# A change to a kernel

A Trainium2 kernel in raw Bass. Each change is traced through the code before it is run; then its result is given, and at the end why.

## The inputs

From the reference program:

~~~python
kernel_name = 'mk_cond_seq_d1_seqx_r8_391b67'
~~~

The reference program's inputs, by name, type and shape:

~~~text
x: float32 [128, 32, 128]
cond_1024: float32 [128, 128]
L0_cond_W_ada: float32 [128, 768]
L0_cond_b_ada: float32 [768]
L0_cond_Wq: float32 [128, 128]
L0_cond_bq: float32 [128]
L0_cond_Wk: float32 [128, 128]
L0_cond_bk: float32 [128]
L0_cond_Wv: float32 [128, 128]
L0_cond_bv: float32 [128]
L0_cond_Wo: float32 [128, 128]
L0_cond_bo: float32 [128]
L0_cond_W1: float32 [128, 512]
L0_cond_b1: float32 [512]
L0_cond_W2: float32 [512, 128]
L0_cond_b2: float32 [128]
~~~

## The kernel

This version passes the check below. Parts that the changes do not touch are left out, as marked.

~~~python
from contextlib import ExitStack
import concourse.bass as bass
from concourse import mybir
F32 = mybir.dt.float32
ALU = mybir.AluOpType
ACT = mybir.ActivationFunctionType
AX = mybir.AxisListType
class Step:
    def __init__(self, pair, parity):
        self.pair, self.parity = pair, parity
        self.t = pair * 2 + parity
    def plus(self, d):
        parity = (self.parity + d) % 2
        return Step(self.pair + (self.parity + d - parity) // 2, parity)
def dit_block(nc, x, cond, W_ada, b_ada, Wq, bq, Wk, bk, Wv, bv, Wo, bo, W1, b1, W2, b2, out):
    B, N, D = x.shape
    P = 128
    HD = 8
    H = D // HD
    Q4 = 4
    HQ = H // Q4
    FF = W1.shape[1]
    FC = FF // P
    GROUPS = B // Q4
    SB = 4
    T = SB * P
    NS = GROUPS // SB
    BS = SB * Q4
# ... lines 29 to 35 stand in the diff
        def sb(name, shape):
            return ctx.enter_context(nc.sbuf_tensor(name, shape, F32))
        def pb(name):
            return ctx.enter_context(nc.psum_tensor(name, [P, T], F32))
        def sem(name):
            return ctx.enter_context(nc.semaphore(name))
        x_sb = sb("x_sb", [P, NS * T])
        wada_sb = sb("wada_sb", [P, 6 * D])
        cond_sb = sb("cond_sb", [B, D])
        condT = sb("condT", [D, B])
# ... lines 46 to 54 stand in the diff
        bn = sb("bn", [P, GROUPS, 6])
        mean = [sb(f"mean{i}", [P, GROUPS]) for i in (1, 2)]
        rstd = [sb(f"rstd{i}", [P, GROUPS]) for i in (1, 2)]
        ln_dif, ln_m2, ln_sq, ln_var = (sb(n, [P, GROUPS]) for n in ("ln_dif", "ln_m2", "ln_sq", "ln_var"))
# ... lines 59 to 65 stand in the diff
        vexp = [sb(f"vexp{i}", [P, BS, Q4, HQ, VW]) for i in range(2)]
        smax = [sb(f"smax{i}", [P, H]) for i in range(2)]
        sdif = [sb(f"sdif{i}", [P, H * N]) for i in range(2)]
        prob = [sb(f"prob{i}", [P, H * N]) for i in range(2)]
        probT = [sb(f"probT{i}", [P, H * N]) for i in range(2)]
        rsum = [sb(f"rsum{i}", [P, H]) for i in range(2)]
        attn = [sb(f"attn{i}", [P, SB, D]) for i in range(2)]
        attnT = sb("attnT", [P, T])
        zT = sb("zT", [D, T])
        hid = sb("hid", [P, FC, T])
        ps_s = [pb("ps_s0"), pb("ps_s1")]
# ... lines 77 to 89 stand in the diff
        (q_ps, k_ps, v_ps, q_ready, k_ready, v_ready, vx_ready, vexp_ready) = map(sem, (
            "q_ps", "k_ps", "v_ps", "q_ready", "k_ready", "v_ready", "vx_ready", "vexp_ready"))
        kexp_in = [sem(f"kexp_in{i}") for i in range(2)]
        (s_ps, max_ready, dif_ready, prob_ready, probT_ps, probT_ready, o_ps, rsum_ready, attn_ready) = map(sem, (
            "s_ps", "max_ready", "dif_ready", "prob_ready", "probT_ps", "probT_ready", "o_ps", "rsum_ready",
            "attn_ready"))
        (attnT_ps, attnT_ready, wo_ps, z_ready, zT_ps, x2_ready) = map(sem, (
            "attnT_ps", "attnT_ready", "wo_ps", "z_ready", "zT_ps", "x2_ready"))
        (ff_ps, hid_ready, w2_ps, z2_ready, z2T_ps, y_ready, y_out) = map(sem, (
            "ff_ps", "hid_ready", "w2_ps", "z2_ready", "z2T_ps", "y_ready", "y_out"))
        def tokens(t):
            return x_sb[:, bass.ds(t * T, T)]
        def ada(r, t):
            return adaT[:, r, bass.ds(t * BS, BS)].unsqueeze(2).to_broadcast([D, BS, N])
        def per_batch(ap):
            return ap.rearrange("p (b q) -> p b q", q=N)
        def per_group(stat, t):
            return stat[:, bass.ds(t * SB, SB)].unsqueeze(2).to_broadcast([P, SB, D])
        SHIFT1, SCALE1, GATE1, SHIFT2, SCALE2, GATE2 = range(6)
        block = ctx.enter_context(nc.Block())
        def both_phases_loop(eng, body):
            body(Step(0, 0), True, False)
            with eng.Fori(0, (NS - 2) // 2) as i:
                body(Step(i, 1), False, False)
                body(Step(i + 1, 0), False, False)
# ... lines 115 to 142 stand in the diff
            with sp.Fori(0, NS) as t:
                sp.wait_ge(y_ready, t + 1 + FREE)
                sp.dma_start(out[bass.ds(t * BS, BS)].rearrange("(g b) q d -> (b q) g d", g=SB),
                             tokens(t).rearrange("p (g d) -> p g d", g=SB)).then_inc(y_out, 16)
# ... lines 147 to 169 stand in the diff
                nc.gpsimd.tensor_tensor(xn3, x3, per_group(mean[ln], s.t), ALU.subtract).then_inc(xn_sub, 1)
                pool.wait_ge(xn_sub, s.t + 1 + n)
                pool.wait_ge(consts_ready, 1)
                nc.gpsimd.tensor_tensor(xn3, xn3, per_group(rstd[ln], s.t), ALU.mult).then_inc(xn_ready, 1)
            def shift(s, ln):
                n = ln * NS
                pool.wait_ge(h_scaled, s.t + 1 + n)
                pool.wait_ge(consts_ready, 1)
                h = per_batch(hT[s.parity][:, :])
                nc.gpsimd.tensor_tensor(h, h, ada(SHIFT2 if ln else SHIFT1, s.t), ALU.add).then_inc(h_ready, 1)
# ... lines 180 to 192 stand in the diff
            for p in range(2):
# ... lines 194 to 231 stand in the diff
        def _(pe):
            for done in (attnT_ps, wo_ps, zT_ps, w2_ps, z2T_ps):
# ... lines 234 to 240 stand in the diff
                last.then_inc(xnT_ps, 1)
            def project(s, w, bank, done):
                nc.tensor.matmul(bank[:, :], w[:, :], hT[s.parity][:, :], start=True, stop=True).then_inc(done, 1)
            def scores(s, j):
                for b in range(Q4):
                    q = slice(j * P + b * N, j * P + (b + 1) * N)
                    last = nc.tensor.matmul(ps_s[j % 2][b * N:(b + 1) * N, :], qT[s.parity][:, q],
                                            kexp[s.parity][:, :, q], start=True, stop=True)
                last.then_inc(s_ps, 1)
            def prob_transposes(j):
                for g in range(HQ):
                    c = slice(g * P, (g + 1) * P)
                    last = nc.tensor.transpose(ps_p[j % 2][:, c], prob[j % 2][:, c], ident[:, :])
                last.then_inc(probT_ps, 1)
            def values(s, j):
                for b in range(Q4):
                    for g in range(HQ):
                        o = g * Q4 * VW
                        last = nc.tensor.matmul(ps_o[j % 2][b * N:(b + 1) * N, o:o + Q4 * VW],
                                                probT[j % 2][:, g * P + b * N:g * P + (b + 1) * N],
# ... lines 261 to 276 stand in the diff
            project(Step(0, 0), wq_sb, ps_m[0], q_ps)
# ... lines 278 to 298 stand in the diff
                        else:
                            pe.wait_ge(x2_ready, s.t - 1 + FREE)
                        xn_transposes(s.plus(1), 0)
                    if j == 1 and not final:
                        pe.wait_ge(h_scaled, s.t + 2)
                        project(s.plus(1), wq_sb, ps_m[0], q_ps)
                    if j == 2 and not final:
                        pe.wait_ge(q_ready, s.t + 2)
# ... lines 307 to 323 stand in the diff
                            pe.wait_ge(k_ready, 1)
# ... lines 325 to 331 stand in the diff
            def attn_transposes(s, k_read):
                pe.wait_ge(attn_ready, s.t * SB + SB)
                pe.wait_ge(k_ready, k_read)
                for j in range(SB):
                    last = nc.tensor.transpose(ps_m[1][:, j * P:(j + 1) * P], attn[s.parity][:, j, :], ident[:, :])
                last.then_inc(attnT_ps, 1)
            def out_project(s):
                pe.wait_ge(attnT_ready, s.t + 1)
                nc.tensor.matmul(ps_m[1][:, :], wo_sb[:, :], attnT[:, :], start=True, stop=True).then_inc(wo_ps, 1)
            def branch_transposes(s, v_read):
                pe.wait_ge(v_ready, v_read)
                pe.wait_ge(z_ready, s.t + 1 + FREE)
# ... lines 344 to 390 stand in the diff
        def _(act):
            act.dma_start(wada_sb[:, :], W_ada).then_inc(w_ada_in, 16)
            act.dma_start(cond_sb[:, :], cond).then_inc(w_ada_in, 16)
            for dst, src in ((wk_sb, Wk), (wq_sb, Wq), (wv_in, Wv)):
                act.dma_start(dst[:, :], src).then_inc(w_qkv_in, 16)
            act.dma_start(wo_sb[:, :], Wo).then_inc(w_late_in, 16)
# ... lines 397 to 417 stand in the diff
                if not early:
                    act.wait_ge(o_ps, s.t * SB - SB)
                rows = slice(h4 * N, (h4 + 1) * N)
                nc.scalar.activation(vexp[s.parity][rows, :, h4, :, 0:HD],
                                     vx[rows, :].rearrange("k (b g d) -> k b g d", b=BS, g=HQ),
# ... lines 423 to 428 stand in the diff
            def take_probT(n, j, early=False):
                act.wait_ge(probT_ps, n + 1)
# ... lines 431 to 449 stand in the diff
                    if j == 1 and not final:
# ... lines 451 to 478 stand in the diff
            steps = [0]
            def ln_link(instruction):
                steps[0] += 1
                instruction.then_inc(ln_step, 1)
                dve.wait_ge(ln_step, steps[0])
            def group_stats(t, j):
                nc.vector.bn_stats(bn[:, bass.ds(t * SB + j, 1), :],
                                   x_sb[:, bass.ds(t * T + j * D, D)]).then_inc(bn_done, 1)
            def combine(ln, c0, c1):
                c = slice(c0, c1)
                me, m2e, mo, m2o = (bn[:, c, i] for i in (1, 2, 4, 5))
                nc.vector.tensor_tensor(mean[ln][:, c], me, mo, ALU.add).then_inc(ln_step, 1)
                nc.vector.tensor_tensor(ln_dif[:, c], me, mo, ALU.subtract).then_inc(ln_step, 1)
                steps[0] += 2
                ln_link(nc.vector.tensor_tensor(ln_m2[:, c], m2e, m2o, ALU.add))
                nc.vector.tensor_scalar(mean[ln][:, c], mean[ln][:, c], 0.5, None, ALU.mult).then_inc(ln_step, 1)
                nc.vector.scalar_tensor_tensor(ln_sq[:, c], ln_dif[:, c], 0.25, ln_dif[:, c], ALU.mult,
                                               ALU.mult).then_inc(ln_step, 1)
                steps[0] += 2
                ln_link(nc.vector.tensor_scalar(ln_m2[:, c], ln_m2[:, c], 1.0 / D, EPS, ALU.mult, ALU.add))
                nc.vector.tensor_tensor(ln_var[:, c], ln_m2[:, c], ln_sq[:, c], ALU.add).then_inc(ln_ready, 1)
# ... lines 500 to 515 stand in the diff
                dve.wait_ge(s_ps, n + 1)
                if not early:
                    dve.wait_ge(dif_ready, n - 1)
                nc.vector.tensor_reduce(smax[j % 2][:, :], heads, axis=AX.X, op=ALU.max).then_inc(max_ready, 1)
                dve.wait_ge(max_ready, n + 1)
                if not early:
                    dve.wait_ge(prob_ready, n - 1)
                nc.vector.tensor_tensor(sdif[j % 2][:, :].rearrange("p (h k) -> p h k", h=H), heads,
                                        smax[j % 2][:, :].unsqueeze(2).to_broadcast([P, H, N]),
                                        ALU.subtract).then_inc(dif_ready, 1)
            def normalize_heads(s, j, n, early):
                heads = ps_o[j % 2][:, 0:H * VW].rearrange("p (h w) -> p h w", w=VW)
                dve.wait_ge(o_ps, n + 1)
                if not early:
                    dve.wait_ge(attn_ready, n - 1)
                nc.vector.reciprocal(rsum[j % 2][:, :].unsqueeze(2), heads[:, :, HD:VW]).then_inc(rsum_ready, 1)
                dve.wait_ge(rsum_ready, n + 1)
                if j == 0 and not early:
                    dve.wait_ge(attnT_ps, s.t - 1 + FREE)
                nc.vector.tensor_tensor(attn[s.parity][:, j, :].rearrange("p (h d) -> p h d", d=HD),
                                        heads[:, :, 0:HD], rsum[j % 2][:, :].unsqueeze(2).to_broadcast([P, H, HD]),
                                        ALU.mult).then_inc(attn_ready, 1)
            def gate(s, r, bias, bank, ps_done, zT_read, done):
                dve.wait_ge(ps_done, s.t + 1 + FREE)
                dve.wait_ge(zT_read, s.t + FREE)
                nc.vector.scalar_tensor_tensor(per_batch(zT[:, :]), per_batch(bank[:, :]), biasT[:, bias:bias + 1],
                                               ada(r, s.t), ALU.add, ALU.mult).then_inc(done, 1)
# ... lines 543 to 621 stand in the diff
_INS = ['x', 'cond_1024', 'L0_cond_W_ada', 'L0_cond_b_ada', 'L0_cond_Wq', 'L0_cond_bq', 'L0_cond_Wk', 'L0_cond_bk',
        'L0_cond_Wv', 'L0_cond_bv', 'L0_cond_Wo', 'L0_cond_bo', 'L0_cond_W1', 'L0_cond_b1', 'L0_cond_W2',
        'L0_cond_b2']
def kernel(**inputs):
# ... lines 626 to 640 left out
~~~

## The check

Each version is built for the chip and then run in the instruction-level simulator with its race detector on. The run must end, and the outputs must be finite and agree with the reference within bounds. A version can fail by a data race, a semaphore race, a deadlock, NaN or inf, wrong values, a read of memory that it has not written, or a refusal by the build. The simulator fills memory that was never written with NaN and refuses most reads of bytes that still belong to an earlier tile.

## Change 1, to the kernel above

~~~diff
--- before.py
+++ after.py
@@ -29,7 +29,7 @@
     VW = HD + 1
     EPS = 1e-05
     SCALE = float(1.0 / (HD ** 0.5))
-    KINC = 16 * H
+    KINC = 16 * HQ
     FREE = 1
     assert N == 32 and D == P and B % (Q4 * SB) == 0 and NS % 2 == 0
     with ExitStack() as ctx:
@@ -46,9 +46,12 @@
         wq_sb, wk_sb, wv_in, wv_sb, wo_sb = (sb(n, [P, D]) for n in ("wq_sb", "wk_sb", "wv_in", "wv_sb", "wo_sb"))
         w1_sb = sb("w1_sb", [P, FF])
         w2_sb = sb("w2_sb", [P, FC * D])
-        bias_rows = sb("bias_rows", [P, P])
-        biasT = sb("biasT", [P, 15])
-        ADA_B, Q_B, K_B, O_B, F2_B, F1_B, V_B = 0, 6, 7, 8, 9, 10, 14
+        bias_rows = [sb(f"bias_rows{i}", [P, P]) for i in range(2)]
+        NB0, NB1 = 9, 2 + FC
+        biasT = sb("biasT", [P, NB0 + NB1])
+        ADA_B, Q_B, K_B, V_B, O_B, F2_B, F1_B = 0, 6, 7, 8, NB0, NB0 + 1, NB0 + 2
+        kmask = sb("kmask", [P, Q4])
+        kbias = sb("kbias", [P, Q4])
         adaT = sb("adaT", [D, 6, B])
         ident = sb("ident", [P, P])
         minus_half = sb("minus_half", [P, GROUPS])
@@ -59,7 +62,7 @@
         xn = [sb(f"xn{i}", [P, T]) for i in range(2)]
         hT = [sb(f"hT{i}", [D, T]) for i in range(2)]
         qT = [sb(f"qT{i}", [P, T]) for i in range(2)]
-        kT = [sb(f"kT{i}", [P, T]) for i in range(2)]
+        kTm = sb("kTm", [P, Q4, T])
         vT = sb("vT", [P, T])
         vx = sb("vx", [P, T])
         kexp = [sb(f"kexp{i}", [P, H, T]) for i in range(2)]
@@ -77,13 +80,15 @@
         ps_p = [pb("ps_p0"), pb("ps_p1")]
         ps_o = [pb("ps_o0"), pb("ps_o1")]
         ps_m = [pb("ps_m0"), pb("ps_m1")]
-        ps_ff = [ps_s[0], ps_s[1], ps_m[1], ps_o[1]]
+        ps_ff = [ps_s[0], ps_s[1], ps_o[1], ps_p[1]]
         x_in = [sem(f"x_in{t}") for t in range(NS)]
-        (w_ada_in, w_qkv_in, w_late_in, rows_in) = map(sem, ("w_ada_in", "w_qkv_in", "w_late_in", "rows_in"))
-        (rows_zero, id_zero, id_ready, consts_ready, kexp_zero, vexp_zero, vexp_ones, wv_ready) = map(sem, (
-            "rows_zero", "id_zero", "id_ready", "consts_ready", "kexp_zero", "vexp_zero", "vexp_ones", "wv_ready"))
-        (setupT_ready, setupT_copied, ada_ps, ada_ready) = map(sem, (
-            "setupT_ready", "setupT_copied", "ada_ps", "ada_ready"))
+        (w_ada_in, w_qkv_in, w_late_in) = map(sem, ("w_ada_in", "w_qkv_in", "w_late_in"))
+        rows_in = [sem(f"rows_in{i}") for i in range(2)]
+        (rows_zero, id_zero, id_ready, consts_ready, vexp_zero, vexp_ones, wv_ready) = map(sem, (
+            "rows_zero", "id_zero", "id_ready", "consts_ready", "vexp_zero", "vexp_ones", "wv_ready"))
+        kexp_zero = [sem(f"kexp_zero{i}") for i in range(2)]
+        (setupT_ready, setupT_copied, ada_ps, ada_ready, kmask_ready, kbias_ready, table_loaded) = map(sem, (
+            "setupT_ready", "setupT_copied", "ada_ps", "ada_ready", "kmask_ready", "kbias_ready", "table_loaded"))
         (bn_done, ln_step, ln_ready, rstd_ready, xn_sub, xn_ready) = map(sem, (
             "bn_done", "ln_step", "ln_ready", "rstd_ready", "xn_sub", "xn_ready"))
         (xnT_ps, h_scaled, h_ready) = map(sem, ("xnT_ps", "h_scaled", "h_ready"))
@@ -115,28 +120,36 @@
             body(Step(NS // 2 - 1, 1), False, True)
         @block.sync
         def _(sp):
-            for t in range(NS):
+            def load_x(t):
                 sp.dma_start(x_sb[:, t * T:(t + 1) * T].rearrange("p (g d) -> p g d", g=SB),
                              x[t * BS:(t + 1) * BS].rearrange("(g b) q d -> (b q) g d", g=SB)).then_inc(x_in[t], 16)
-                if t == 0:
-                    sp.wait_ge(rows_zero, 1)
-                    rows = [(b_ada, ADA_B, 6), (bq, Q_B, 1), (bk, K_B, 1), (bo, O_B, 1), (b2, F2_B, 1), (b1, F1_B, FC)]
-                    for src, r, n in rows:
-                        sp.dma_start(bias_rows[r:r + n, :], src.rearrange("(r p) -> r p", p=P)).then_inc(rows_in, 16)
-                    sp.dma_start(bias_rows[V_B:V_B + 1, :].rearrange("o (h g d) -> o h g d", h=Q4, g=HQ),
-                                 bv.rearrange("(o g h d) -> o h g d", o=1, g=HQ, h=Q4)).then_inc(rows_in, 16)
-            def expand_k(s):
+            def load_row(i, src, r, n):
+                sp.dma_start(bias_rows[i][r:r + n, :], src.rearrange("(r p) -> r p", p=P)).then_inc(rows_in[i], 16)
+            load_x(0)
+            sp.wait_ge(rows_zero, 2)
+            load_row(0, b_ada, ADA_B, 6)
+            load_row(0, bk, K_B, 1)
+            load_row(0, bq, Q_B, 1)
+            sp.dma_start(bias_rows[0][V_B:V_B + 1, :].rearrange("o (h g d) -> o h g d", h=Q4, g=HQ),
+                         bv.rearrange("(o g h d) -> o h g d", o=1, g=HQ, h=Q4)).then_inc(rows_in[0], 16)
+            load_x(1)
+            load_x(2)
+            load_row(1, bo, 0, 1)
+            load_row(1, b2, 1, 1)
+            load_row(1, b1, 2, FC)
+            for t in range(3, NS):
+                load_x(t)
+            def expand_k(s, early=False):
                 sp.wait_ge(k_ready, s.t + 1)
-                sp.wait_ge(s_ps, s.t * SB - SB)
-                for h in range(H):
-                    rows = slice(h * HD, (h + 1) * HD)
-                    sp.dma_start(kexp[s.parity][rows, h, :], kT[s.parity][rows, :]).then_inc(kexp_in[s.parity], 16)
+                if not early:
+                    sp.wait_ge(s_ps, s.t * SB - SB)
+                for g in range(HQ):
+                    rows = slice(g * Q4 * HD, (g + 1) * Q4 * HD)
+                    sp.dma_start(kexp[s.parity][rows, g * Q4:(g + 1) * Q4, :],
+                                 kTm[rows, :, :]).then_inc(kexp_in[s.parity], 16)
             for t in range(2):
-                sp.wait_ge(kexp_zero, t + 2)
-                sp.wait_ge(k_ready, t + 1)
-                for h in range(H):
-                    rows = slice(h * HD, (h + 1) * HD)
-                    sp.dma_start(kexp[t][rows, h, :], kT[t][rows, :]).then_inc(kexp_in[t], 16)
+                sp.wait_ge(kexp_zero[t], 2)
+                expand_k(Step(0, t), True)
             with sp.Fori(1, NS // 2) as i:
                 expand_k(Step(i, 0))
                 expand_k(Step(i, 1))
@@ -147,23 +160,21 @@
             sp.wait_ge(y_out, 16 * NS)
         @block.gpsimd
         def _(pool):
-            pool.memset(bias_rows[:, :], 0.0).then_inc(rows_zero, 1)
+            for i in range(2):
+                pool.memset(bias_rows[i][:, :], 0.0).then_inc(rows_zero, 1)
             pool.memset(ident[:, :], 0.0).then_inc(id_zero, 1)
             pool.memset(minus_half[:, :], -0.5).then_inc(consts_ready, 1)
             pool.wait_ge(id_zero, 1)
             pool.affine_select(out=ident[:, :], in_=ident[:, :], compare_op=ALU.not_equal, fill=1.0, base=0,
                                pattern=[[-1, P]], channel_multiplier=1).then_inc(id_ready, 1)
-            pool.wait_ge(w_qkv_in, 48)
-            pool.tensor_copy(wv_sb[:, :].rearrange("p (h g d) -> p h g d", h=Q4, g=HQ),
-                             wv_in[:, :].rearrange("p (g h d) -> p h g d", h=Q4, g=HQ)).then_inc(wv_ready, 1)
-            pool.memset(kexp[0][:, H // 2:H, :], 0.0).then_inc(kexp_zero, 1)
             def rstd_of(ln, c0, c1, count):
                 pool.wait_ge(ln_ready, count)
                 pool.tensor_tensor(rstd[ln][:, c0:c1], ln_var[:, c0:c1], minus_half[:, c0:c1],
                                    ALU.pow).then_inc(rstd_ready, 1)
-            def normalize(s, ln):
+            def normalize(s, ln, unused=False):
                 n = ln * NS
-                pool.wait_ge(xnT_ps, s.t - 1 + n)
+                if not unused:
+                    pool.wait_ge(xnT_ps, s.t - 1 + n)
                 pool.wait_ge(consts_ready, 1)
                 x3 = tokens(s.t).rearrange("p (g d) -> p g d", g=SB)
                 xn3 = xn[s.parity][:, :].rearrange("p (g d) -> p g d", g=SB)
@@ -180,13 +191,15 @@
             pool.wait_ge(consts_ready, 1)
             rstd_of(0, 0, SB, 1)
             pool.wait_ge(rstd_ready, 1)
-            x3 = tokens(0).rearrange("p (g d) -> p g d", g=SB)
-            xn3 = xn[0][:, :].rearrange("p (g d) -> p g d", g=SB)
-            nc.gpsimd.tensor_tensor(xn3, x3, per_group(mean[0], 0), ALU.subtract).then_inc(xn_sub, 1)
-            pool.wait_ge(xn_sub, 1)
-            nc.gpsimd.tensor_tensor(xn3, xn3, per_group(rstd[0], 0), ALU.mult).then_inc(xn_ready, 1)
+            normalize(Step(0, 0), 0, True)
+            pool.wait_ge(w_qkv_in, 48)
+            pool.tensor_copy(wv_sb[:, :].rearrange("p (h g d) -> p h g d", h=Q4, g=HQ),
+                             wv_in[:, :].rearrange("p (g h d) -> p h g d", h=Q4, g=HQ)).then_inc(wv_ready, 1)
             shift(Step(0, 0), 0)
-            rstd_of(0, SB, GROUPS, 2)
+            pool.memset(kexp[0][:, H // 2:H, :], 0.0).then_inc(kexp_zero[0], 1)
+            rstd_of(0, SB, 2 * SB, 2)
+            pool.wait_ge(rstd_ready, 2)
+            normalize(Step(0, 1), 0, True)
             for p in range(2):
                 pool.memset(vexp[p][:, :, :, :, :], 0.0).then_inc(vexp_zero, 1)
             pool.wait_ge(vexp_zero, 2)
@@ -194,38 +207,33 @@
                 for h4 in range(Q4):
                     pool.memset(vexp[p][32 * h4:32 * h4 + 32, :, h4, :, HD:VW], 1.0).then_inc(vexp_ones, 1)
             pool.wait_ge(vexp_ones, 2 * Q4)
-            pool.wait_ge(rstd_ready, 2)
-            x3 = tokens(1).rearrange("p (g d) -> p g d", g=SB)
-            xn3 = xn[1][:, :].rearrange("p (g d) -> p g d", g=SB)
-            nc.gpsimd.tensor_tensor(xn3, x3, per_group(mean[0], 1), ALU.subtract).then_inc(xn_sub, 1)
-            pool.wait_ge(xn_sub, 2)
-            nc.gpsimd.tensor_tensor(xn3, xn3, per_group(rstd[0], 1), ALU.mult).then_inc(xn_ready, 1)
-            pool.memset(kexp[1][:, :, :], 0.0).then_inc(kexp_zero, 1)
+            shift(Step(0, 1), 0)
+            rstd_of(0, 2 * SB, 3 * SB, 3)
+            pool.wait_ge(rstd_ready, 3)
             normalize(Step(1, 0), 0)
-            with pool.Fori(0, (NS - 4) // 2 + 0) as i:
-                for d in (1, 2):
-                    s = Step(i, 0).plus(d)
-                    shift(s, 0)
-                    normalize(s.plus(2), 0)
-            shift(Step(NS // 2 - 2, 1), 0)
-            normalize(Step(NS // 2 - 1, 1), 0)
+            rstd_of(0, 3 * SB, GROUPS, 4)
+            pool.wait_ge(rstd_ready, 4)
+            normalize(Step(1, 1), 0)
+            with pool.Fori(1, NS // 2 - 1) as i:
+                for parity in range(2):
+                    shift(Step(i, parity), 0)
+                    normalize(Step(i + 1, parity), 0)
             shift(Step(NS // 2 - 1, 0), 0)
             shift(Step(NS // 2 - 1, 1), 0)
-            rstd_of(1, 0, (NS - 2) * SB, 3)
-            pool.wait_ge(rstd_ready, 3)
+            rstd_of(1, 0, (NS - 2) * SB, 5)
+            pool.wait_ge(rstd_ready, 5)
             normalize(Step(0, 0), 1)
             normalize(Step(0, 1), 1)
             shift(Step(0, 0), 1)
-            rstd_of(1, (NS - 2) * SB, GROUPS, 4)
-            pool.wait_ge(rstd_ready, 4)
             normalize(Step(1, 0), 1)
-            with pool.Fori(0, (NS - 4) // 2) as i:
-                for d in (1, 2):
-                    s = Step(i, 0).plus(d)
-                    shift(s, 1)
-                    normalize(s.plus(2), 1)
-            shift(Step(NS // 2 - 2, 1), 1)
-            normalize(Step(NS // 2 - 1, 1), 1)
+            shift(Step(0, 1), 1)
+            rstd_of(1, (NS - 2) * SB, GROUPS, 6)
+            pool.wait_ge(rstd_ready, 6)
+            normalize(Step(1, 1), 1)
+            with pool.Fori(1, NS // 2 - 1) as i:
+                for parity in range(2):
+                    shift(Step(i, parity), 1)
+                    normalize(Step(i + 1, parity), 1)
             shift(Step(NS // 2 - 1, 0), 1)
             shift(Step(NS // 2 - 1, 1), 1)
         @block.tensor
@@ -234,7 +242,7 @@
                 pe.sem_inc(done, FREE)
             def xn_transposes(s, ln):
                 pe.wait_ge(xn_ready, s.t + 1 + ln * NS)
-                bank = ps_p[s.parity] if ln else ps_m[0]
+                bank = ps_p[0] if ln else ps_m[0]
                 for j in range(SB):
                     last = nc.tensor.transpose(bank[:, j * P:(j + 1) * P], xn[s.parity][:, j * P:(j + 1) * P],
                                                ident[:, :])
@@ -261,16 +269,22 @@
                                                 vexp[s.parity][:, j * Q4 + b, :, g, :], start=True, stop=True)
                 last.then_inc(o_ps, 1)
             pe.wait_ge(id_ready, 1)
-            pe.wait_ge(rows_in, 16 * 7)
-            nc.tensor.transpose(ps_m[0][:, 0:P], bias_rows[:, :], ident[:, :]).then_inc(setupT_ready, 1)
             pe.wait_ge(w_ada_in, 32)
             nc.tensor.transpose(ps_m[1][:, 0:P], cond_sb[:, :], ident[:, :]).then_inc(setupT_ready, 1)
-            pe.wait_ge(setupT_copied, 2)
-            for r in range(6):
-                bank, c = ps_o[r // 4], r % 4 * B
-                nc.tensor.matmul(bank[:, c:c + B], wada_sb[:, r * D:(r + 1) * D], condT[:, :],
+            pe.wait_ge(rows_in[0], 16 * 4)
+            nc.tensor.transpose(ps_p[0][:, 0:P], bias_rows[0][:, :], ident[:, :]).then_inc(setupT_ready, 1)
+            pe.wait_ge(setupT_copied, 1)
+            def condition(r, bank):
+                nc.tensor.matmul(bank[:, :B], wada_sb[:, r * D:(r + 1) * D], condT[:, :],
                                  start=True, stop=True).then_inc(ada_ps, 1)
+            condition(SCALE1, ps_o[0])
+            condition(SHIFT1, ps_o[1])
             xn_transposes(Step(0, 0), 0)
+            condition(GATE1, ps_s[0])
+            condition(SHIFT2, ps_s[1])
+            pe.wait_ge(ada_ready, 2)
+            condition(SCALE2, ps_o[0])
+            condition(GATE2, ps_o[1])
             pe.wait_ge(h_ready, 1)
             pe.wait_ge(w_qkv_in, 48)
             project(Step(0, 0), wk_sb, ps_m[1], k_ps)
@@ -278,21 +292,21 @@
             pe.wait_ge(wv_ready, 1)
             pe.wait_ge(q_ready, 1)
             project(Step(0, 0), wv_sb, ps_m[0], v_ps)
-            pe.wait_ge(kexp_in[0], KINC)
-            scores(Step(0, 0), 0)
+            pe.wait_ge(rows_in[1], 16 * 3)
+            nc.tensor.transpose(ps_p[1][:, 0:P], bias_rows[1][:, :], ident[:, :]).then_inc(setupT_ready, 1)
+            pe.wait_ge(ada_ready, 6)
+            pe.wait_ge(setupT_copied, 3)
+            pe.wait_ge(vexp_ones, 2 * Q4)
+            pe.wait_ge(w_late_in, 48)
             def attend(s, first, final):
                 for j in range(SB):
                     n = s.t * SB + j
-                    if j < SB - 1:
-                        if not (first and j == 0):
-                            pe.wait_ge(dif_ready, n)
-                        scores(s, j + 1)
-                    elif not final:
-                        nx = s.plus(1)
-                        pe.wait_ge(dif_ready, n)
-                        pe.wait_ge(q_ready, nx.t + 1)
-                        pe.wait_ge(kexp_in[nx.parity], (nx.pair + 1) * KINC)
-                        scores(nx, 0)
+                    if j == 0:
+                        pe.wait_ge(q_ready, s.t + 1)
+                        pe.wait_ge(kexp_in[s.parity], (s.pair + 1) * KINC)
+                    if not (first and j < 2):
+                        pe.wait_ge(dif_ready, n - 1)
+                    scores(s, j)
                     if j == 0 and not final:
                         if first:
                             pe.wait_ge(v_ready, 1)
@@ -307,17 +321,18 @@
                         project(s.plus(1), wv_sb, ps_m[0], v_ps)
                     if j == 3 and not first:
                         out_project(s.plus(-1))
-                    pe.wait_ge(prob_ready, n + 1)
+                    if not (first and j == 0):
+                        pe.wait_ge(prob_ready, n)
+                        if not (first and j < 3):
+                            pe.wait_ge(probT_ready, n - 2)
+                        prob_transposes((j - 1) % SB)
                     if not (first and j < 2):
+                        before = s if j > 1 else s.plus(-1)
                         pe.wait_ge(probT_ready, n - 1)
-                    prob_transposes(j)
-                    if not (first and j == 0):
-                        before = s if j else s.plus(-1)
-                        pe.wait_ge(probT_ready, n)
                         pe.wait_ge(vexp_ready, before.t * Q4 + Q4)
-                        if not (first and j < 3):
-                            pe.wait_ge(attn_ready, n - 2)
-                        values(before, (j - 1) % SB)
+                        if not (first and j < 4):
+                            pe.wait_ge(attn_ready, n - 3)
+                        values(before, (j - 2) % SB)
                     if j == 0 and not final:
                         pe.wait_ge(h_ready, s.t + 2)
                         if first:
@@ -325,7 +340,7 @@
                         else:
                             pe.wait_ge(z_ready, s.t - 1 + FREE)
                         project(s.plus(1), wk_sb, ps_m[1], k_ps)
-                    if j == 1 and not first:
+                    if j == 2 and not first:
                         attn_transposes(s.plus(-1), NS if final else s.t + 2)
                     if j == 3 and not first:
                         branch_transposes(s.plus(-1), NS if final else s.t + 2)
@@ -344,47 +359,59 @@
                 for j in range(SB):
                     last = nc.tensor.transpose(ps_m[0][:, j * P:(j + 1) * P], zT[:, j * P:(j + 1) * P], ident[:, :])
                 last.then_inc(zT_ps, 1)
-            pe.wait_ge(vexp_ones, 2 * Q4)
-            pe.wait_ge(w_late_in, 48)
             both_phases_loop(pe, attend)
+            def up(s, c, first):
+                if c == 0:
+                    pe.wait_ge(h_ready, s.t + 1 + NS)
+                if not first:
+                    pe.wait_ge(hid_ready, s.t * FC - FC + c + 1)
+                nc.tensor.matmul(ps_ff[c][:, :], w1_sb[:, c * P:(c + 1) * P], hT[s.parity][:, :],
+                                 start=True, stop=True).then_inc(ff_ps, 1)
             last_s = Step(NS // 2 - 1, 1)
+            s0 = Step(0, 0)
+            pe.wait_ge(prob_ready, GROUPS)
+            pe.wait_ge(probT_ready, GROUPS - 2)
+            prob_transposes(SB - 1)
+            pe.wait_ge(probT_ready, GROUPS - 1)
+            pe.wait_ge(attn_ready, GROUPS - 3)
+            values(last_s, SB - 2)
+            xn_transposes(s0, 1)
             pe.wait_ge(probT_ready, GROUPS)
             pe.wait_ge(attn_ready, GROUPS - 2)
             values(last_s, SB - 1)
+            pe.wait_ge(dif_ready, GROUPS)
+            up(s0, 0, True)
+            up(s0, 1, True)
             attn_transposes(last_s, NS)
+            up(s0, 2, True)
             out_project(last_s)
-            xn_transposes(Step(0, 0), 1)
+            up(s0, 3, True)
+            pe.wait_ge(h_scaled, NS + 1)
+            xn_transposes(s0.plus(1), 1)
             pe.wait_ge(x2_ready, NS - 1 + FREE)
             branch_transposes(last_s, NS)
-            def up(s, first):
-                pe.wait_ge(h_ready, s.t + 1 + NS)
-                for c in range(FC):
-                    if not first:
-                        pe.wait_ge(hid_ready, s.t * FC - FC + c + 1)
-                    nc.tensor.matmul(ps_ff[c][:, :], w1_sb[:, c * P:(c + 1) * P], hT[s.parity][:, :],
-                                     start=True, stop=True).then_inc(ff_ps, 1)
             def branch2_transposes(s):
-                pe.wait_ge(z2_ready, s.t + 1)
+                pe.wait_ge(z2_ready, s.t + 1 + FREE)
                 pe.wait_ge(x2_ready, NS + FREE)
                 pe.wait_ge(y_ready, s.t + FREE)
                 for j in range(SB):
                     last = nc.tensor.transpose(ps_m[0][:, j * P:(j + 1) * P], zT[:, j * P:(j + 1) * P], ident[:, :])
                 last.then_inc(z2T_ps, 1)
             def feed(s, first, final):
-                up(s, first)
                 if not first:
+                    for c in range(FC):
+                        up(s, c, False)
                     branch2_transposes(s.plus(-1))
-                if not final:
-                    if not first:
-                        pe.wait_ge(h_scaled, s.t + NS)
-                    xn_transposes(s.plus(1), 1)
+                    if not final:
+                        pe.wait_ge(h_scaled, s.t + 1 + NS)
+                        xn_transposes(s.plus(1), 1)
                 for c in range(FC):
                     pe.wait_ge(hid_ready, s.t * FC + c + 1)
+                    if c == 0 and not first:
+                        pe.wait_ge(z2_ready, s.t + FREE)
                     last = nc.tensor.matmul(ps_o[0][:, :], w2_sb[:, c * D:(c + 1) * D], hid[:, c, :],
                                             start=(c == 0), stop=(c == FC - 1))
                 last.then_inc(w2_ps, 1)
-            pe.wait_ge(z_ready, NS + FREE)
-            pe.wait_ge(attn_ready, GROUPS)
             both_phases_loop(pe, feed)
             branch2_transposes(last_s)
         @block.scalar
@@ -397,21 +424,28 @@
             act.dma_start(w1_sb[:, :], W1).then_inc(w_late_in, 16)
             act.dma_start(w2_sb[:, :].rearrange("p (c d) -> p c d", c=FC),
                           W2.rearrange("(c p) d -> p c d", p=P)).then_inc(w_late_in, 16)
+            act.wait_ge(consts_ready, 1)
+            nc.scalar.activation(prob[0][:, 0:1], minus_half[:, 0:1], ACT.Exp).then_inc(table_loaded, 1)
             def with_bias(dst, bank, r, done):
                 nc.scalar.activation(dst, bank[:, :], ACT.Identity, bias=biasT[:, r:r + 1]).then_inc(done, 1)
             def take_k(s, early=False):
                 act.wait_ge(k_ps, s.t + 1)
                 if not early:
-                    act.wait_ge(kexp_in[s.parity], s.pair * KINC)
-                with_bias(kT[s.parity][:, :], ps_m[1], K_B, k_ready)
+                    before = s.plus(-1)
+                    act.wait_ge(kexp_in[before.parity], (before.pair + 1) * KINC)
+                for h4 in range(Q4):
+                    last = nc.scalar.activation(kTm[:, h4, :], ps_m[1][:, :], ACT.Identity,
+                                                scale=kmask[:, h4:h4 + 1], bias=kbias[:, h4:h4 + 1])
+                last.then_inc(k_ready, 1)
             def take_q(s, early=False):
                 act.wait_ge(q_ps, s.t + 1)
                 if not early:
                     act.wait_ge(s_ps, s.t * SB - SB)
                 with_bias(qT[s.parity][:, :], ps_m[0], Q_B, q_ready)
-            def take_v(s):
+            def take_v(s, early=False):
                 act.wait_ge(v_ps, s.t + 1)
-                act.wait_ge(vx_ready, s.t)
+                if not early:
+                    act.wait_ge(vx_ready, s.t)
                 with_bias(vT[:, :], ps_m[0], V_B, v_ready)
             def place_v(s, h4, early=False):
                 act.wait_ge(vx_ready, s.t + 1)
@@ -423,6 +457,8 @@
                                      ACT.Copy).then_inc(vexp_ready, 1)
             def exps(n, j, early=False):
                 act.wait_ge(dif_ready, n + 1)
+                if early:
+                    act.wait_ge(table_loaded, 1)
                 if not early:
                     act.wait_ge(probT_ps, n - 1)
                 nc.scalar.activation(prob[j % 2][:, :], sdif[j % 2][:, :], ACT.Exp, scale=SCALE).then_inc(prob_ready, 1)
@@ -431,19 +467,24 @@
                 if not early:
                     act.wait_ge(o_ps, n - 1)
                 nc.scalar.activation(probT[j % 2][:, :], ps_p[j % 2][:, :], ACT.Copy).then_inc(probT_ready, 1)
+            def gelu(s, c, first):
+                act.wait_ge(ff_ps, s.t * FC + c + 1)
+                if not first:
+                    act.wait_ge(w2_ps, s.t + FREE)
+                nc.scalar.activation(hid[:, c, :], ps_ff[c][:, :], ACT.Gelu,
+                                     bias=biasT[:, F1_B + c:F1_B + c + 1]).then_inc(hid_ready, 1)
             def take_attnT(t):
                 act.wait_ge(attnT_ps, t + 1 + FREE)
                 act.wait_ge(wo_ps, t + FREE)
                 nc.scalar.activation(attnT[:, :], ps_m[1][:, :], ACT.Copy).then_inc(attnT_ready, 1)
-            act.wait_ge(setupT_copied, 1)
+            act.wait_ge(kbias_ready, 1)
             s0 = Step(0, 0)
             take_k(s0, True)
             take_q(s0, True)
+            take_v(s0, True)
             act.wait_ge(vexp_zero, 2)
-            take_v(s0)
             for h4 in range(Q4):
                 place_v(s0, h4, True)
-            exps(0, 0, True)
             def attend(s, first, final):
                 for j in range(SB):
                     n = s.t * SB + j
@@ -451,28 +492,29 @@
                         take_q(s.plus(1), first)
                     if j == 2 and not final:
                         take_v(s.plus(1))
-                    take_probT(n, j, first and j < 2)
+                    if not (first and j == 0):
+                        take_probT(n - 1, (j - 1) % SB, first and j < 3)
                     if j == 3 and not final:
                         place_v(s.plus(1), 0, first)
                         place_v(s.plus(1), 1, first)
-                    if not (final and j == SB - 1):
-                        exps(n + 1, j + 1, first and j == 0)
+                    exps(n, j, first and j < 2)
                     if j == 0 and not final:
-                        take_k(s.plus(1), first)
-                    if j == 1 and not first:
+                        take_k(s.plus(1))
+                    if j == 2 and not first:
                         take_attnT(s.t - 1)
                     if j == 3 and not final:
                         place_v(s.plus(1), 2, first)
                         place_v(s.plus(1), 3, first)
             both_phases_loop(act, attend)
-            take_attnT(NS - 1)
+            take_probT(GROUPS - 1, SB - 1)
+            for c in range(FC):
+                if c == 2:
+                    take_attnT(NS - 1)
+                gelu(s0, c, True)
             def gelus(s, first, final):
-                for c in range(FC):
-                    act.wait_ge(ff_ps, s.t * FC + c + 1)
-                    if not first:
-                        act.wait_ge(w2_ps, s.t + FREE)
-                    nc.scalar.activation(hid[:, c, :], ps_ff[c][:, :], ACT.Gelu,
-                                         bias=biasT[:, F1_B + c:F1_B + c + 1]).then_inc(hid_ready, 1)
+                if not first:
+                    for c in range(FC):
+                        gelu(s, c, False)
             both_phases_loop(act, gelus)
         @block.vector
         def _(dve):
@@ -500,16 +542,17 @@
             def scale_h(s, ln, early=False):
                 n = ln * NS
                 dve.wait_ge(xnT_ps, s.t + 1 + n)
-                if ln:
+                if ln and not early:
                     dve.wait_ge(ff_ps, s.t * FC - FC)
                 elif not early:
                     dve.wait_ge(v_ps, s.t - 1)
-                bank = ps_p[s.parity] if ln else ps_m[0]
+                bank = ps_p[0] if ln else ps_m[0]
                 nc.vector.tensor_tensor(per_batch(hT[s.parity][:, :]), per_batch(bank[:, :]),
                                         ada(SCALE2 if ln else SCALE1, s.t), ALU.mult).then_inc(h_scaled, 1)
-            def v_blocks(s):
+            def v_blocks(s, early=False):
                 dve.wait_ge(v_ready, s.t + 1)
-                dve.wait_ge(vexp_ready, s.t * Q4)
+                if not early:
+                    dve.wait_ge(vexp_ready, s.t * Q4)
                 nc.vector.transpose(vx[:, :], vT[:, :]).then_inc(vx_ready, 1)
             def less_max(n, j, early=False):
                 heads = ps_s[j % 2][:, :].rearrange("p (h k) -> p h k", h=H)
@@ -543,79 +586,100 @@
             def add_branch(s, ps_done, done):
                 dve.wait_ge(ps_done, s.t + 1 + FREE)
                 nc.vector.tensor_tensor(tokens(s.t), ps_m[0][:, :], tokens(s.t), ALU.add).then_inc(done, 1)
-            for done in (x2_ready, z_ready, y_ready):
+            for done in (x2_ready, z_ready, z2_ready, y_ready):
                 dve.sem_inc(done, FREE)
-            dve.memset(kexp[0][:, 0:H // 2, :], 0.0).then_inc(kexp_zero, 1)
+            def stats_of(t):
+                for j in range(SB):
+                    group_stats(t, j)
             dve.wait_ge(x_in[0], 16)
-            for j in range(SB):
-                group_stats(0, j)
+            stats_of(0)
             dve.wait_ge(bn_done, SB)
             combine(0, 0, SB)
+            dve.wait_ge(id_ready, 1)
+            nc.vector.tensor_reduce(kmask[:, :], ident[:, :].rearrange("p (g h d) -> p h g d", g=HQ, h=Q4),
+                                    axis=AX.XY, op=ALU.add).then_inc(kmask_ready, 1)
             dve.wait_ge(setupT_ready, 1)
-            nc.vector.tensor_copy(biasT[:, :], ps_m[0][:, 0:15]).then_inc(setupT_copied, 1)
+            nc.vector.tensor_copy(condT[:, :], ps_m[1][:, 0:P]).then_inc(setupT_copied, 1)
             dve.wait_ge(setupT_ready, 2)
-            nc.vector.tensor_copy(condT[:, :], ps_m[1][:, 0:P]).then_inc(setupT_copied, 1)
+            nc.vector.tensor_copy(biasT[:, 0:NB0], ps_p[0][:, 0:NB0]).then_inc(setupT_copied, 1)
             dve.wait_ge(setupT_copied, 2)
-            for r in range(6):
-                bank, c = ps_o[r // 4], r % 4 * B
-                dve.wait_ge(ada_ps, 4 if r < 4 else 6)
-                nc.vector.tensor_scalar(adaT[:, r, :], bank[:, c:c + B], biasT[:, ADA_B + r:ADA_B + r + 1],
+            dve.wait_ge(kmask_ready, 1)
+            nc.vector.tensor_scalar(kbias[:, :], kmask[:, :], biasT[:, K_B:K_B + 1], None, ALU.mult).then_inc(
+                kbias_ready, 1)
+            def take_condition(count, r, bank):
+                dve.wait_ge(ada_ps, count)
+                nc.vector.tensor_scalar(adaT[:, r, :], bank[:, :B], biasT[:, ADA_B + r:ADA_B + r + 1],
                                         1.0 if r in (SCALE1, SCALE2) else 0.0, ALU.add, ALU.add).then_inc(ada_ready, 1)
-            dve.wait_ge(ada_ready, 6)
+            take_condition(1, SCALE1, ps_o[0])
+            take_condition(2, SHIFT1, ps_o[1])
+            dve.wait_ge(ada_ready, 2)
             scale_h(Step(0, 0), 0, True)
-            for t in range(1, NS):
-                dve.wait_ge(x_in[t], 16)
-            with dve.Fori(1, NS) as t:
-                for j in range(SB):
-                    group_stats(t, j)
-            dve.wait_ge(bn_done, GROUPS)
-            combine(0, SB, GROUPS)
-            v_blocks(Step(0, 0))
-            less_max(0, 0, True)
+            dve.memset(kexp[0][:, 0:H // 2, :], 0.0).then_inc(kexp_zero[0], 1)
+            dve.wait_ge(x_in[1], 16)
+            stats_of(1)
+            dve.wait_ge(bn_done, 2 * SB)
+            dve.wait_ge(rstd_ready, 1)
+            combine(0, SB, 2 * SB)
+            take_condition(3, GATE1, ps_s[0])
+            take_condition(4, SHIFT2, ps_s[1])
+            take_condition(5, SCALE2, ps_o[0])
+            take_condition(6, GATE2, ps_o[1])
+            dve.wait_ge(setupT_ready, 3)
+            nc.vector.tensor_copy(biasT[:, NB0:NB0 + NB1], ps_p[1][:, 0:NB1]).then_inc(setupT_copied, 1)
+            v_blocks(Step(0, 0), True)
+            for p in range(2):
+                dve.memset(kexp[1][:, p * H // 2:(p + 1) * H // 2, :], 0.0).then_inc(kexp_zero[1], 1)
             def attend(s, first, final):
                 for j in range(SB):
                     n = s.t * SB + j
-                    if not (final and j == SB - 1):
-                        less_max(n + 1, j + 1, first and j == 0)
+                    less_max(n, j, first and j < 2)
                     if j == 0 and not final:
                         scale_h(s.plus(1), 0, first)
                     if j == 3 and not first:
                         gate(s.plus(-1), GATE1, O_B, ps_m[1], wo_ps, zT_ps, z_ready)
-                    if not (first and j == 0):
-                        before = s if j else s.plus(-1)
-                        normalize_heads(before, (j - 1) % SB, n - 1, first and j < 3)
+                    if not (first and j < 2):
+                        normalize_heads(s if j > 1 else s.plus(-1), (j - 2) % SB, n - 2, first)
                     if j == 2 and not final:
                         v_blocks(s.plus(1))
                     if j == 3 and not first:
                         add_branch(s.plus(-1), zT_ps, x2_ready)
                         dve.wait_ge(x2_ready, s.t + FREE)
-                        for g in range(SB):
-                            group_stats(s.plus(-1).t, g)
+                        stats_of(s.plus(-1).t)
+                    if first:
+                        for t in ((2,), (3, 4), (5, 6), (7,))[j]:
+                            dve.wait_ge(x_in[t], 16)
+                            stats_of(t)
+                        if j == 0:
+                            dve.wait_ge(bn_done, 3 * SB)
+                            dve.wait_ge(rstd_ready, 2)
+                            combine(0, 2 * SB, 3 * SB)
+                        if j == 3:
+                            dve.wait_ge(bn_done, GROUPS)
+                            dve.wait_ge(rstd_ready, 3)
+                            combine(0, 3 * SB, GROUPS)
                     if final and j == 0:
                         dve.wait_ge(bn_done, GROUPS + (NS - 2) * SB)
-                        dve.wait_ge(rstd_ready, 2)
+                        dve.wait_ge(rstd_ready, 4)
                         combine(1, 0, (NS - 2) * SB)
             both_phases_loop(dve, attend)
             last_s = Step(NS // 2 - 1, 1)
+            normalize_heads(last_s, SB - 2, GROUPS - 2, False)
+            scale_h(Step(0, 0), 1, True)
             normalize_heads(last_s, SB - 1, GROUPS - 1, False)
             gate(last_s, GATE1, O_B, ps_m[1], wo_ps, zT_ps, z_ready)
-            scale_h2_first = Step(0, 0)
-            dve.wait_ge(xnT_ps, 1 + NS)
-            nc.vector.tensor_tensor(per_batch(hT[0][:, :]), per_batch(ps_p[0][:, :]), ada(SCALE2, 0),
-                                    ALU.mult).then_inc(h_scaled, 1)
+            scale_h(Step(0, 1), 1, True)
             add_branch(last_s, zT_ps, x2_ready)
             dve.wait_ge(x2_ready, NS + FREE)
-            for g in range(SB):
-                group_stats(last_s.t, g)
+            stats_of(last_s.t)
             dve.wait_ge(bn_done, 2 * GROUPS)
-            dve.wait_ge(rstd_ready, 3)
+            dve.wait_ge(rstd_ready, 5)
             combine(1, (NS - 2) * SB, GROUPS)
             def feed(s, first, final):
                 if not first:
                     gate(s.plus(-1), GATE2, F2_B, ps_o[0], w2_ps, z2T_ps, z2_ready)
                     add_branch(s.plus(-1), z2T_ps, y_ready)
-                if not final:
-                    scale_h(s.plus(1), 1)
+                    if not final:
+                        scale_h(s.plus(1), 1)
             both_phases_loop(dve, feed)
             gate(last_s, GATE2, F2_B, ps_o[0], w2_ps, z2T_ps, z2_ready)
             add_branch(last_s, z2T_ps, y_ready)
~~~

### Trace

1. Hunks in order.
   - `KINC` becomes `16 * HQ`.
   - `bias_rows` splits in two, `biasT` is renumbered, and `kmask` and `kbias` are added. `kT[2]` becomes the single `kTm [P, Q4, T]`.
   - `ps_ff` becomes s0, s1, o1, p1. `rows_in` and `kexp_zero` become lists, and `kmask_ready`, `kbias_ready` and `table_loaded` are new.
   - Sync: load order, and four expansion DMAs per step.
   - Pool: setup, `rstd_of` split into six counts, new loops.
   - PE: setup matmuls, prob transposes lag by 1 and values by 2, new tail, new feed.
   - ScalarE: masked `take_k`, lagged `take_probT`, `gelu` split out.
   - VectorE: mask, bias, conditions, spread statistics, lagged normalize, new tail.

2. Sizes. The cond transpose fills `[:, 0:P]` and `condT` is `[D, B]`, so B=128, GROUPS=32, NS=8, T=512, H=16, HQ=4. `ps_ff` has four banks, so FC=4. `kTm` is 8 KiB where two `kT` took 4 KiB, and `bias_rows` adds 0.5 KiB. The visible tensors total roughly 165 to 175 KiB against about 208 KiB, so space is no issue.

3. Bias indices. `bias_rows[0]` holds ADA 0-5, Q 6, K 7, V 8, and `NB0 = 9`. Rows 0, 1 and 2-5 of the second go to columns 9, 10 and 11-14, which match `O_B`, `F2_B`, `F1_B`. DMA counts are 4 and 3 against waits of `16 * 4` and `16 * 3`. Both memsets precede `rows_zero` 2.

4. Is the masked expansion right? `kmask` sums ident over g and d, giving 1 where row p belongs to h4. `kTm[:, h4]` is mask·k + mask·bias. Rows 32g..32g+31 go to heads 4g..4g+3, so row 8h+d is nonzero only at head h. The values match the old per-head copy. Each expansion adds 64, which is `KINC`. The scale and bias operands are `[P,1]` SBUF columns, which ScalarE takes. `kbias_ready` follows both `kmask_ready` and `setupT_copied` 2, so the mask and Q, K, V biases exist before ScalarE reads them.

5. Only the last of four activations increments `k_ready`. Can SP or PE run ahead of the first three? The Trainium skill's TensorE page calls the ScalarE queue strict FIFO, and its PSUM page has engine-attached updates fire on completion. The last of four equal-sized ops therefore comes after the others. It is the one place that leans on in-order completion of ScalarE.

6. Single `kTm`: `take_k(s+1)` waits `kexp_in` of s at `(pair+1)*KINC`. For s+1=1 that is `kexp_in[0] >= 64`; for 2, `kexp_in[1] >= 64`; for 7, `kexp_in[0] >= 256`. All reads of the old contents are done. Can a later expansion help meet the count? The next one of that parity needs a later `k_ready`, which ScalarE raises only after this wait. One expansion per parity is in flight.

7. `kexp_zero[0]` gets one VectorE and one Pool increment, `kexp_zero[1]` two from VectorE; both are awaited at 2. `p * H // 2` gives 0 and 8, so all 16 heads are covered.

8. Setup banks. cond transpose goes to `ps_m[1]`, biases to `ps_p[0]`. Conditions 1, 2 go to o0, o1, 3, 4 to s0, s1, and 5, 6 to o0, o1 after `ada_ready` 2. The k project reuses `ps_m[1]` after `setupT_copied` 1. The second bias transpose uses `ps_p[1]`. PE waits `ada_ready` 6 and `setupT_copied` 3 before attending, so no setup read meets scores or prob transposes.

9. Setup progress. VectorE reaches `scale_h(0)` after two conditions; Pool shift 0 then gives `h_ready` 1. Pool `rstd_of` count 2 waits on `combine` 2, which needs only `x_in[1]` and `rstd_ready` 1. Pool reaches `vexp_ones` 8 before `shift(Step(0, 1), 0)`, so PE's wait closes. Shift 1 needs `h_scaled` 2 from VectorE's first j=0, fed by normalize 1, already done. No cycle.

10. Statistics. Combines raise `ln_ready` to 1, 2, 3, 4, then 5, 6, and the six `rstd_of` calls use the same numbers. First-trip statistics cover t=2; 3,4; 5,6; 7, so `bn_done` is 32 at j=3. At final j=0, steps 1..6 have added t=0..5, 24 more, matching `(NS - 2) * SB`. Pool normalize 3 awaits `rstd_ready` 4 from first j=3, while VectorE there needs only `rstd_ready` 3, after Pool shift 1. It closes.

11. Attend, first trip. n=0: scores 0. n=1: scores 1, prob transpose 0 after `prob_ready` 1. n=2: scores after `dif_ready` 1, prob transpose 1, values 0 after `probT_ready` 1. n=3: `probT_ready` 1 frees `ps_p[0]`, values 1. n=4: values 2 waits `attn_ready` 1, which frees `ps_o[0]`.
    ScalarE's `take_probT(n - 1)` waits `o_ps` n-2, the values two heads-groups earlier. At n=3 it is 1, given at PE n=2.
    The middle trip s=3, n=12 to 15, follows the same distances.

12. `ps_m[0]` at s=1, j=0: `x2_ready` 1 is already met by the FREE increment. Does anything order `xn_transposes(2)` after `take_v(1)` reads that bank? PE waited `prob_ready` 3 at n=3. ScalarE issues `take_v(1)` at j=2 before `exps(2)`, which makes that 3. The question closes on that line.
    `ps_m[1]` at s=1, j=0: `z_ready` 1 is trivial too, but `kexp_in[1] >= 64` follows `k_ready` 2.

13. The attention transpose moves to j=2. `attn_ready` 4s comes from VectorE j=1, whose `o_ps` 4s comes from PE j=1. `take_attnT` is at ScalarE j=2, and `out_project` follows at PE j=3. VectorE `normalize_heads` of group 4s waits `attnT_ps` s.t-1+FREE, raised at PE step s-1. `place_v(s+1)` waits `o_ps` 4s, also reached by j=1.

14. Tail. The last prob transpose uses `ps_p[1]` after `probT_ready` 30. `xn_transposes(s0, 1)` uses `ps_p[0]` after 31. Values 31 waits 32. `up` 0, 1 follow `dif_ready` 32; `up` 2 on `ps_o[1]` follows `attn_ready` 32 in `attn_transposes`; `up` 3 on `ps_p[1]` follows `probT_ready` 32. `ps_m[1]` was last read by gate of step 6, which VectorE issues before the normalize giving `attn_ready` 32.
    ScalarE runs gelu 0, 1, `take_attnT(7)`, gelu 2, 3, in PE's order. VectorE's `scale_h(0)` needs `xnT_ps` 9, issued before values 31, so normalize 31 is not starved. Pool's `rstd_of` 6 comes after shifts 0 and 1, which feed `up` and step 1. No cycle.

15. `hT` under the early `scale_h`: `xnT_ps` 9 and 10 come after the step-7 v project on PE, whose matmuls complete in order.

16. Feed. s=1: `up` waits `hid_ready` 1..4, branch transposes wait `z2_ready` 2, w2 waits `z2_ready` 2 before overwriting `ps_o[0]`. The new FREE on `z2_ready` agrees with both. `scale_h(2)` waits `ff_ps` 4. s=7: `hid_ready` 25..28, `gelu` waits `w2_ps` 8, and the trailing branch waits `z2_ready` 9. `ps_p[0]` is reused only after `h_scaled` s.t+9.

17. Small items. `table_loaded` orders the dummy Exp write to `prob[0]` before `exps`. O, F1 and F2 bias reads follow PE work issued after `setupT_copied` 3. `AX.XY` over a four-dimension view is a plain free-axis fp32 reduction.

18. Nothing followed to a failure. The riskiest access is PE's `ps_m[0]` write at s=1, j=0, with its trivial `x2_ready` wait; it is closed by `pe.wait_ge(prob_ready, n)` at n=3. Some doubt stays with the single `k_ready` increment. The forecast is that the version passes.

Verdict before the run: it passes the check (chance of passing: 87 in 100).

### Result

The version passed the check.

## Why change 1 passed

A near version failed with a semaphore race:

~~~text
SemaphoreRace: DVE (I-1700) increments semaphore 117:kexp_zero from 2 to 3 and is not ordered after SP (I-69)'s wait for it >= 2, which can be met by Pool (I-163) (incremented it to 2) and also by this update: on hardware the wait may pass after either.
~~~

From that version to this one (the hunks that bear on the fault; 4 others are left out):

~~~diff
--- before.py
+++ after.py
@@ -85,6 +85,7 @@
         (w_ada_in, w_qkv_in, w_late_in) = map(sem, ("w_ada_in", "w_qkv_in", "w_late_in"))
         rows_in = [sem(f"rows_in{i}") for i in range(2)]
-        (rows_zero, id_zero, id_ready, consts_ready, kexp_zero, vexp_zero, vexp_ones, wv_ready) = map(sem, (
-            "rows_zero", "id_zero", "id_ready", "consts_ready", "kexp_zero", "vexp_zero", "vexp_ones", "wv_ready"))
+        (rows_zero, id_zero, id_ready, consts_ready, vexp_zero, vexp_ones, wv_ready) = map(sem, (
+            "rows_zero", "id_zero", "id_ready", "consts_ready", "vexp_zero", "vexp_ones", "wv_ready"))
+        kexp_zero = [sem(f"kexp_zero{i}") for i in range(2)]
         (setupT_ready, setupT_copied, ada_ps, ada_ready, kmask_ready, kbias_ready, table_loaded) = map(sem, (
             "setupT_ready", "setupT_copied", "ada_ps", "ada_ready", "kmask_ready", "kbias_ready", "table_loaded"))
@@ -146,11 +149,9 @@
                                  kTm[rows, :, :]).then_inc(kexp_in[s.parity], 16)
             for t in range(2):
-                sp.wait_ge(kexp_zero, 2 * t + 2)
-                expand_k(Step(0, t))
+                sp.wait_ge(kexp_zero[t], 2)
+                expand_k(Step(0, t), True)
             with sp.Fori(1, NS // 2) as i:
-                for parity in range(2):
-                    s = Step(i, parity)
-                    sp.wait_ge(s_ps, s.t * SB - SB)
-                    expand_k(s)
+                expand_k(Step(i, 0))
+                expand_k(Step(i, 1))
             with sp.Fori(0, NS) as t:
                 sp.wait_ge(y_ready, t + 1 + FREE)
@@ -196,5 +197,5 @@
                              wv_in[:, :].rearrange("p (g h d) -> p h g d", h=Q4, g=HQ)).then_inc(wv_ready, 1)
             shift(Step(0, 0), 0)
-            pool.memset(kexp[0][:, H // 2:H, :], 0.0).then_inc(kexp_zero, 1)
+            pool.memset(kexp[0][:, H // 2:H, :], 0.0).then_inc(kexp_zero[0], 1)
             rstd_of(0, SB, 2 * SB, 2)
             pool.wait_ge(rstd_ready, 2)
@@ -613,5 +615,5 @@
             dve.wait_ge(ada_ready, 2)
             scale_h(Step(0, 0), 0, True)
-            dve.memset(kexp[0][:, 0:H // 2, :], 0.0).then_inc(kexp_zero, 1)
+            dve.memset(kexp[0][:, 0:H // 2, :], 0.0).then_inc(kexp_zero[0], 1)
             dve.wait_ge(x_in[1], 16)
             stats_of(1)
@@ -627,5 +629,5 @@
             v_blocks(Step(0, 0), True)
             for p in range(2):
-                dve.memset(kexp[1][:, p * H // 2:(p + 1) * H // 2, :], 0.0).then_inc(kexp_zero, 1)
+                dve.memset(kexp[1][:, p * H // 2:(p + 1) * H // 2, :], 0.0).then_inc(kexp_zero[1], 1)
             def attend(s, first, final):
                 for j in range(SB):
~~~

The easiest place to break was the zero fill of `kexp`, awaited by SP before the expansion DMAs. The near version used one semaphore. VectorE's `kexp[0]` half, Pool's `kexp[0]` half and VectorE's two `kexp[1]` halves all incremented `kexp_zero`, and SP waited `2 * t + 2`, so 2 for t=0.

VectorE's `kexp[1]` memsets follow `v_blocks(Step(0, 0), True)`. That chain comes through `h_ready` 1, which Pool raises before its own `kexp[0]` memset, and nothing makes VectorE wait for that memset. VectorE could therefore supply the second increment. SP would then write `kexp[0]`, and Pool could zero heads 8 to 15 afterwards. The message states the semaphore half of this: DVE (I-1700), likely the first `kexp[1]` memset, can also meet SP's wait for >= 2. The overwritten data is not run.

This version has `kexp_zero[0]`, incremented only by the two `kexp[0]` fills, and `kexp_zero[1]`, incremented only by the two `kexp[1]` fills. `sp.wait_ge(kexp_zero[t], 2)` needs every increment of its semaphore, so no other increment can replace one. The rule comes from the message: a wait must not be satisfiable by an unordered alternative increment.

The trace in hindsight. The forecast was right. Step 7 decided it, by listing two increments per semaphore against a wait of 2. It did not say that a shared count would let a `kexp[1]` fill stand in for Pool's. Step 5 is false in "It is the one place that leans on in-order completion of ScalarE": step 12 leans on it too, since `take_v(1)` precedes `exps(2)` and PE waits `prob_ready` 3. The pass settles in the checker the doubt about one `k_ready` increment for four activations, and the `ps_m[0]` reuse. It settles neither for the chip. B=128 and FC=4 were inferred from printed shapes.

To carry over. When fills of two buffers are split across engines, list every increment that could meet each intermediate wait. A wait below the semaphore's total is safe if each other increment is ordered after it or after the increments that it counts, and one semaphore per buffer, awaited at its full count, removes the question.
